# A change to a kernel

A Trainium2 kernel in Tile for eight cores. Each change is traced through the code before it is run; then its result is given, and at the end why.

## The inputs

From the reference program:

~~~python
kernel_name = 'mk_audio_tower_d1_tok_audfeat1024_r4_910d22'
~~~

The reference program's inputs, by name, type and shape, before any split over the cores:

~~~text
x: bfloat16 [32, 250, 256]
L0_tok_ln_gamma: bfloat16 [512]
L0_tok_ln_beta: bfloat16 [512]
L0_tok_W: bfloat16 [256, 512]
L0_tok_b: bfloat16 [256]
L0_attn_W_q: bfloat16 [256, 256]
L0_attn_W_k: bfloat16 [256, 256]
L0_attn_W_v: bfloat16 [256, 256]
L0_attn_b_q: bfloat16 [256]
L0_attn_b_k: bfloat16 [256]
L0_attn_b_v: bfloat16 [256]
L0_ffn_shared_up: bfloat16 [1024, 256]
L0_ffn_shared_gate: bfloat16 [1024, 256]
L0_ffn_shared_down: bfloat16 [256, 1024]
L0_ffn_routed_up: bfloat16 [7, 1024, 256]
L0_ffn_routed_gate: bfloat16 [7, 1024, 256]
L0_ffn_routed_down: bfloat16 [7, 256, 1024]
L0_ffn_router_w: bfloat16 [7, 256]
~~~

## The kernel

This version passes the check below.

~~~python
from concourse import bass, mybir
from concourse.dve_ops import TENSOR_TENSOR_REDUCE
from concourse.masks import make_identity
F32 = mybir.dt.float32
BF = mybir.dt.bfloat16
F16 = mybir.dt.float16
I32 = mybir.dt.int32
ACT = mybir.ActivationFunctionType
ALU = mybir.AluOpType
AX = mybir.AxisListType
CORES = ("core_a", "core_b", "hbm")
NB, T, D, FI, E, DFF = 4, 125, 256, 512, 7, 1024
TOK = NB * T
SL = 2 * TOK
GROUP = [list(range(8))]
GROUPS = [[7], [0, 1], [2, 3, 4], [5, 6]]
def input_shard_spec():
    return {
        "x": (CORES, None, None),
        "L0_ffn_shared_gate": (CORES, None),
        "L0_ffn_shared_up": (CORES, None),
        "L0_ffn_shared_down": (None, CORES),
        "L0_ffn_routed_gate": (None, CORES, None),
        "L0_ffn_routed_up": (None, CORES, None),
        "L0_ffn_routed_down": (None, None, CORES),
    }
def two(ap):
    return ap.rearrange("p (j t) -> p j t", j=2)
def kernel(tc, ins, outs):
    nc = tc.nc
    with (
        tc.sbuf_pool(name="const", bufs=1) as cp,
        tc.sbuf_pool(name="work", bufs=2) as wp,
        tc.psum_pool(name="psum", bufs=1) as pp,
    ):
        k = Kernel(tc, nc, ins, outs[0], cp, wp, pp)
        with tc.manual_schedule(engines={nc.tensor.engine, nc.scalar.engine, nc.vector.engine, nc.gpsimd.engine}):
            with tc.sbuf_pool(name="early", bufs=1) as ep:
                k.front(ep)
            with tc.sbuf_pool(name="late", bufs=1, reuse_waits="tile") as lp:
                k.ffn(lp)
class Kernel:
    def __init__(self, tc, nc, ins, out, cp, wp, pp):
        self.tc, self.nc, self.ins, self.out = tc, nc, ins, out
        self.cp, self.wp, self.pp = cp, wp, pp
    def bank(self, shape, dt, tag="g"):
        return self.pp.tile(shape, dt, name=tag, tag=tag, bufs=4 if tag == "g" else 2)
    def front(self, ep):
        nc, ins, cp, wp, tc = self.nc, self.ins, self.cp, self.wp, self.tc
        zero = ep.tile([128, 512], BF, name="zero")
        nc.vector.memset(zero[:], 0.0)
        xt = ep.tile([T, NB, FI], BF, name="xt")
        wtok = ep.tile([128, 2, FI], BF, name="wtok")
        for b in range(NB):
            nc.sync.dma_start(out=xt[:, b, :], in_=ins["x"][b].rearrange("(t r) c -> t (r c)", r=2))
        gb = cp.tile([8, 128], BF, name="gb")
        rows = cp.tile([16, 128], BF, name="rows")
        nc.scalar.dma_start(out=gb[0:4, :], in_=ins["L0_tok_ln_gamma"].rearrange("(c p) -> c p", p=128))
        nc.scalar.dma_start(out=gb[4:8, :], in_=ins["L0_tok_ln_beta"].rearrange("(c p) -> c p", p=128))
        nc.scalar.dma_start(out=wtok[:], in_=ins["L0_tok_W"].rearrange("(k p) f -> p k f", p=128))
        nc.scalar.preload_act_table_set("natural_log_exp_and_others")
        ident = self.ident = cp.tile([128, 128], BF, name="ident")
        make_identity(nc, ident[:])
        eps = cp.tile([128, 1], F32, name="eps")
        nc.gpsimd.memset(eps[:], 1e-5)
        ones = cp.tile([1, 128], BF, name="ones")
        nc.gpsimd.memset(ones[:], 1.0)
        btok = cp.tile([1, D], BF, name="btok")
        nc.gpsimd.dma_start(out=btok[:], in_=ins["L0_tok_b"].rearrange("(o d) -> o d", o=1))
        nc.gpsimd.dma_start(out=rows[0:2, :], in_=ins["L0_attn_b_q"].rearrange("(c p) -> c p", p=128))
        nc.gpsimd.dma_start(out=rows[2:16, :], in_=ins["L0_ffn_router_w"].rearrange("e (c p) -> (e c) p", p=128))
        bv = cp.tile([T, D], BF, name="bv")
        nc.gpsimd.dma_start(out=bv[:], in_=ins["L0_attn_b_v"].rearrange("(o d) -> o d", o=1).broadcast_to([T, D]))
        wq = ep.tile([128, 2, D], BF, name="wq")
        wk = ep.tile([128, 2, D], BF, name="wk")
        wv = ep.tile([128, 2, D], BF, name="wv")
        gn = ep.tile([128, 8, D], BF, name="gn")
        un = ep.tile([128, 8, D], BF, name="un")
        dn = ep.tile([128, 2, 8, 128], BF, name="dn")
        nc.sync.dma_start(out=gn[:, 7, :], in_=ins["L0_ffn_shared_gate"][:, :])
        nc.sync.dma_start(out=un[:, 7, :], in_=ins["L0_ffn_shared_up"][:, :])
        nc.sync.dma_start(out=dn[:, :, 7, :], in_=ins["L0_ffn_shared_down"].rearrange("(k p) f -> p k f", p=128))
        nc.sync.dma_start(out=wq[:], in_=ins["L0_attn_W_q"].rearrange("(k p) f -> p k f", p=128))
        nc.sync.dma_start(out=wk[:], in_=ins["L0_attn_W_k"].rearrange("(k p) f -> p k f", p=128))
        nc.sync.dma_start(out=wv[:], in_=ins["L0_attn_W_v"].rearrange("(k p) f -> p k f", p=128))
        for a, b in ((0, 2), (2, 7)):
            nc.sync.dma_start(out=gn[:, a:b, :], in_=ins["L0_ffn_routed_gate"][a:b].rearrange("e p h -> p e h"))
            nc.sync.dma_start(out=un[:, a:b, :], in_=ins["L0_ffn_routed_up"][a:b].rearrange("e p h -> p e h"))
            for k in range(2):
                nc.sync.dma_start(out=dn[:, k, a:b, :], in_=ins["L0_ffn_routed_down"][a:b, k * 128:(k + 1) * 128, :].rearrange("e p f -> p e f"))
        mine = self.mine = [ep.tile([128, len(g), 768], BF, name=f"mine{i}") for i, g in enumerate(GROUPS)]
        full = self.full = [cp.tile([128, 8, len(g), 768], BF, name=f"full{i}") for i, g in enumerate(GROUPS)]
        self.w = {e: full[i][:, :, j, :] for i, g in enumerate(GROUPS) for j, e in enumerate(g)}
        self.nw = 0
        def warm(n):
            junk = self.pp.tile([128, 512], F32, name="junk", tag=f"acc{self.nw % 2}")
            self.nw += 1
            for _ in range(n):
                nc.tensor.matmul(junk[:], zero[:, 0:128], zero[:], start=True, stop=True)
        halves = []
        def wtrans(e):
            i, j = next((i, g.index(e)) for i, g in enumerate(GROUPS) if e in g)
            p = self.pp.tile([128, 768], BF, name="wt", tag=f"acc{self.nw % 2}")
            self.nw += 1
            for k in range(2):
                nc.tensor.transpose(p[:, k * 128:(k + 1) * 128], gn[:, e, k * 128:(k + 1) * 128], ident[:])
            for k in range(2):
                nc.tensor.transpose(p[:, 256 + k * 128:256 + (k + 1) * 128], un[:, e, k * 128:(k + 1) * 128], ident[:])
            for k in range(2):
                nc.tensor.transpose(p[:, 512 + k * 128:512 + (k + 1) * 128], dn[:, k, e, :], ident[:])
            for h in range(2):
                halves.append(lambda h=h: nc.scalar.copy(mine[i][:, j, h * 384:(h + 1) * 384], p[:, h * 384:(h + 1) * 384]))
        def evac(n=1):
            for _ in range(n):
                halves.pop(0)()
        def stats(src, mv, j, name):
            st = wp.tile([T, 6], F32, name=name + "st")
            nc.vector.bn_stats(st[:], src)
            return lambda: nc.vector.bn_aggr(mv[:, j, :], st[:])
        def rsqrt(mv, name):
            r = wp.tile([T, 2], F32, name=name + "rs")
            nc.scalar.activation(r[:], mv[:, :, 1], ACT.Ln, bias=eps[0:T, :])
            nc.scalar.activation(r[:], r[:], ACT.Exp, scale=-0.5)
            return r
        def normalise(dst, src, mv, r, j):
            nc.vector.tensor_scalar(dst, src, mv[:, j, 0:1], r[:, j:j + 1], ALU.subtract, ALU.mult)
        h1 = self.h2 = cp.tile([T, NB, D], F32, name="h1")
        hnT = ep.tile([128, 2, TOK], BF, name="hnT")
        xn = [ep.tile([T, 2, FI], BF, name=f"xn{g}") for g in range(2)]
        hn = [x[:, :, 0:D] for x in xn]
        xnT = [ep.tile([128, 4, 2, T], BF, name=f"xnT{g}") for g in range(2)]
        mv1 = [wp.tile([T, 2, 2], F32, name=f"mv1{g}") for g in range(2)]
        mv2 = [wp.tile([T, 2, 2], F32, name=f"mv2{g}") for g in range(2)]
        mv3 = [wp.tile([T, 2, 2], F32, name=f"mv3{g}") for g in range(2)]
        wtT = ep.tile([128, 4, D], BF, name="wtT")
        wtg = ep.tile([128, 4, D], BF, name="wtg")
        colf = cp.tile([128, 4], F32, name="colf")
        colb = cp.tile([128, 4], BF, name="colb")
        brow = cp.tile([1, D], BF, name="brow")
        S = [slice(2 * g * T, (2 * g + 2) * T) for g in range(2)]
        B2 = [slice(2 * g, 2 * g + 2) for g in range(2)]
        def x_transpose(g, j):
            p = self.bank([128, 4, T + 1], BF)
            for c in range(4):
                nc.tensor.transpose(p[:, c, 0:T], xn[g][:, j, c * 128:(c + 1) * 128], ident[0:T, 0:T])
            return lambda: (nc.scalar.copy if j else nc.vector.tensor_copy)(xnT[g][:, :, j, :], p[:, :, 0:T])
        def project(g, j):
            q = self.bank([T, D], F32)
            for c in range(4):
                nc.tensor.matmul(q[:], xnT[g][:, c, j, :], wtg[:, c, :], start=(c == 0), stop=False)
            nc.tensor.matmul(q[:], ones[:, 0:T], brow[:], start=False, stop=True)
            return lambda: nc.scalar.activation(h1[:, 2 * g + j, :], q[:], ACT.Relu)
        def hn_transpose(g):
            p = self.bank([128, 2, 2, T + 1], BF)
            for c in range(2):
                for j in range(2):
                    nc.tensor.transpose(p[:, c, j, 0:T], hn[g][:, j, c * 128:(c + 1) * 128], ident[0:T, 0:T])
            nc.vector.tensor_copy(hnT[:, :, S[g]].rearrange("p c (j t) -> p c j t", j=2), p[:, :, :, 0:T])
        qT = ep.tile([128, 2, TOK], BF, name="qT")
        kT = ep.tile([128, 2, TOK], BF, name="kT")
        bqs = cp.tile([128, 2], BF, name="bqs")
        rwt = cp.tile([128, 14], BF, name="rwt")
        self.rw = rwt[:].rearrange("p (e c) -> p c e", c=2)
        vt = ep.tile([T, NB, D], BF, name="vt")
        pe = ep.tile([T, NB, T], BF, name="pe")
        peT = ep.tile([T, NB, T], BF, name="peT")
        nmax = cp.tile([T, NB], F32, name="nmax")
        rinv = cp.tile([T, NB], F32, name="rinv")
        onec = cp.tile([128, 1], BF, name="onec")
        nc.gpsimd.memset(onec[:], 1.0)
        hn3 = self.hn3 = cp.tile([T, NB, D], F16, name="hn3")
        hn3T = self.hn3T = cp.tile([128, 2, TOK], BF, name="hn3T")
        ident16 = self.ident16 = cp.tile([128, 128], F16, name="ident16")
        nc.gpsimd.tensor_copy(ident16[:], ident[:])
        def qk(g):
            pk = self.bank([128, 2, 2 * T], F32)
            pq = self.bank([128, 2, 2 * T], F32)
            for p, w in ((pk, wk), (pq, wq)):
                for m in range(2):
                    for k in range(2):
                        nc.tensor.matmul(p[:, m, :], w[:, k, m * 128:(m + 1) * 128], hnT[:, k, S[g]], start=(k == 0), stop=(k == 1))
            nc.scalar.copy(kT[:, :, S[g]], pk[:])
            return lambda: nc.vector.tensor_scalar(qT[:, :, S[g]], pq[:], 0.0625, None, ALU.mult)
        def values(g):
            p = self.bank([T, 2, D], F32, "m")
            for j in range(2):
                b = 2 * g + j
                for k in range(2):
                    nc.tensor.matmul(p[:, j, :], hnT[:, k, b * T:(b + 1) * T], wv[:, k, :], start=(k == 0), stop=(k == 1))
            return lambda: nc.scalar.copy(vt[:, B2[g], :], p[:])
        def scores(g):
            sp = self.bank([T, 2, T], F32)
            for j in range(2):
                b = 2 * g + j
                kb = slice(b * T, (b + 1) * T)
                for k in range(2):
                    nc.tensor.matmul(sp[:, j, :], bqs[:, k:k + 1].broadcast_to([128, T]), kT[:, k, kb], start=(k == 0), stop=False)
                for k in range(2):
                    nc.tensor.matmul(sp[:, j, :], qT[:, k, kb], kT[:, k, kb], start=False, stop=(k == 1))
            return sp
        def rowmax(g, sp):
            nc.vector.tensor_reduce(nmax[:, B2[g]], sp[:], axis=AX.X, op=ALU.max, negate=True)
            for j in range(2):
                b = 2 * g + j
                nc.scalar.activation(pe[:, b, :], sp[:, j, :], ACT.Exp, bias=nmax[:, b:b + 1])
        def probs(g):
            p = self.bank([T, 2, T + 1], BF)
            for j in range(2):
                nc.tensor.transpose(p[:, j, 0:T], pe[:, 2 * g + j, :], ident[0:T, 0:T])
            nc.vector.tensor_copy(peT[:, B2[g], :], p[:, :, 0:T])
        def attend(g):
            z = self.bank([T, 2], F32, "m")
            p = self.bank([T, 2, D], F32)
            for j in range(2):
                nc.tensor.matmul(z[:, j:j + 1], peT[:, 2 * g + j, :], onec[0:T, :], start=True, stop=True)
            for j in range(2):
                b = 2 * g + j
                nc.tensor.matmul(p[:, j, :], peT[:, b, :], vt[:, b, :], start=True, stop=True)
            nc.vector.reciprocal(rinv[:, B2[g]], z[:])
            for j in range(2):
                b = 2 * g + j
                nc.vector.scalar_tensor_tensor(h1[:, b, :], p[:, j, :], rinv[:, b:b + 1], h1[:, b, :], ALU.mult, ALU.add)
        def stats3(g):
            fs = [stats(h1[:, 2 * g + j, :], mv3[g], j, "c") for j in range(2)]
            for f in fs:
                f()
            return rsqrt(mv3[g], "c")
        def ln3(g, r):
            for j in range(2):
                b = 2 * g + j
                normalise(hn3[:, b, :], h1[:, b, :], mv3[g], r, j)
        def hn3_transpose(g):
            p = self.bank([128, 2, 2, T + 1], F16)
            for j in range(2):
                for c in range(2):
                    nc.tensor.transpose(p[:, c, j, 0:T], hn3[:, 2 * g + j, c * 128:(c + 1) * 128], ident16[0:T, 0:T])
            nc.vector.tensor_copy(hn3T[:, :, S[g]].rearrange("p c (j t) -> p c j t", j=2), p[:, :, :, 0:T])
        gather = tc.collective(replica_groups=GROUP, shared_outs=[f[:] for f in full], sems=len(GROUPS))
        cc = gather.__enter__()
        def send(i):
            cc.remote_dma_broadcast_einops(full[i][:], mine[i][:], remote_sem=cc.sems[i], repeat="R p e f -> S p R e f")
        warm(8)
        rp = self.bank([128, 8], BF, "m")
        nc.tensor.transpose(rp[:], gb[:], ident[0:8, 0:8])
        a0 = stats(xt[:, 0, :], mv1[0], 0, "a")
        a1 = stats(xt[:, 1, :], mv1[0], 1, "a")
        a0()
        a1()
        r = rsqrt(mv1[0], "a")
        a0 = stats(xt[:, 2, :], mv1[1], 0, "a")
        nc.vector.tensor_copy(colf[:], rp[:, 0:4])
        nc.vector.tensor_copy(colb[:], rp[:, 4:8])
        for j in range(2):
            normalise(xn[0][:, j, :], xt[:, j, :], mv1[0], r, j)
        a0()
        for h in range(2):
            p = self.bank([128, 2, D], BF)
            for c in range(2):
                for k in range(2):
                    nc.tensor.transpose(p[:, c, k * 128:(k + 1) * 128], wtok[:, k, (2 * h + c) * 128:(2 * h + c + 1) * 128], ident[:])
            nc.scalar.copy(wtT[:, 2 * h:2 * h + 2, :], p[:])
        a1 = stats(xt[:, 3, :], mv1[1], 1, "a")
        a1()
        t0 = x_transpose(0, 0)
        t1 = x_transpose(0, 1)
        warm(2)
        for c in range(4):
            (nc.vector if c % 2 else nc.gpsimd).tensor_scalar(wtg[:, c, :], wtT[:, c, :], colf[:, c:c + 1], None, ALU.mult)
        t0()
        r = rsqrt(mv1[1], "a")
        t1()
        for j in range(2):
            normalise(xn[1][:, j, :], xt[:, 2 + j, :], mv1[1], r, j)
        bp = self.bank([1, D], F32, "m")
        nc.tensor.matmul(bp[:], ones[:, 0:1], btok[:], start=True, stop=False)
        for c in range(4):
            nc.tensor.matmul(bp[:], colb[:, c:c + 1], wtT[:, c, :], start=False, stop=(c == 3))
        nc.scalar.copy(brow[:], bp[:])
        u0 = project(0, 0)
        u1 = project(0, 1)
        t0 = x_transpose(1, 0)
        t1 = x_transpose(1, 1)
        u0()
        t0()
        u1()
        t1()
        a0 = stats(h1[:, 0, :], mv2[0], 0, "b")
        a1 = stats(h1[:, 1, :], mv2[0], 1, "b")
        a0()
        a1()
        wtrans(7)
        u0 = project(1, 0)
        u1 = project(1, 1)
        r = rsqrt(mv2[0], "b")
        u0()
        u1()
        for j in range(2):
            normalise(hn[0][:, j, :], h1[:, j, :], mv2[0], r, j)
        a0 = stats(h1[:, 2, :], mv2[1], 0, "b")
        a1 = stats(h1[:, 3, :], mv2[1], 1, "b")
        a0()
        a1()
        evac(2)
        send(0)
        wtrans(0)
        rp = self.bank([128, 16], BF, "m")
        nc.tensor.transpose(rp[:], rows[:], ident[0:16, 0:16])
        hn_transpose(0)
        nc.vector.tensor_scalar(bqs[:], rp[:, 0:2], 0.0625, None, ALU.mult)
        nc.vector.tensor_copy(rwt[:], rp[:, 2:16])
        r = rsqrt(mv2[1], "b")
        for j in range(2):
            normalise(hn[1][:, j, :], h1[:, 2 + j, :], mv2[1], r, j)
        evac(1)
        q0 = qk(0)
        q0()
        v0 = values(0)
        hn_transpose(1)
        v0()
        wtrans(1)
        for b in range(NB):
            nc.gpsimd.tensor_add(h1[:, b, :], h1[:, b, :], bv[:])
        sp0 = scores(0)
        rowmax(0, sp0)
        q1 = qk(1)
        q1()
        v1 = values(1)
        evac(1)
        probs(0)
        evac(1)
        sp1 = scores(1)
        rowmax(1, sp1)
        v1()
        evac(1)
        send(1)
        wtrans(2)
        attend(0)
        evac(1)
        wtrans(3)
        probs(1)
        r0 = stats3(0)
        evac(1)
        attend(1)
        wtrans(4)
        evac(1)
        ln3(0, r0)
        r1 = stats3(1)
        evac(1)
        nc.scalar.preload_act_table_set("silu_and_others")
        hn3_transpose(0)
        wtrans(5)
        ln3(1, r1)
        evac(2)
        hn3_transpose(1)
        evac(2)
        self.router()
        wtrans(6)
        evac(2)
        send(2)
        send(3)
        for i in range(len(GROUPS)):
            cc.wait_inc(cc.sems[i], 16, acquire=[full[i][:]])
        gather.__exit__(None, None, None)
    def router(self):
        nc, cp = self.nc, self.cp
        lp = self.bank([T, NB, E], F32, "m")
        for b in range(NB):
            for k in range(2):
                nc.tensor.matmul(lp[:, b, :], self.hn3T[:, k, b * T:(b + 1) * T], self.rw[:, k, :], start=(k == 0), stop=(k == 1))
        iot = cp.tile([T, 2, NB, E], F32, name="iot")
        nc.gpsimd.iota(iot[:], pattern=[[0, 2], [0, NB], [1, E]], base=0, channel_multiplier=0, allow_small_or_imprecise_dtypes=True)
        lg = cp.tile([T, NB, 8], F32, name="lg")
        nc.gpsimd.memset(lg[:, :, E:], -3.0e38)
        nc.vector.tensor_copy(lg[:, :, 0:E], lp[:])
        mx = cp.tile([T, NB, 8], F32, name="mx")
        ix = cp.tile([T, NB, 8], mybir.dt.uint32, name="ix")
        for b in range(NB):
            nc.vector.max(mx[:, b, :], lg[:, b, :])
        for b in range(NB):
            nc.vector.max_index(ix[:, b, :], mx[:, b, :], lg[:, b, :])
        top = ix[:, :, 0:2].rearrange("p b i -> p i b").unsqueeze(3).broadcast_to([T, 2, NB, E])
        oh = self.oh = cp.tile([T, 2, NB, E], F32, name="oh")
        lt = cp.tile([T, 2, NB, E], F32, name="lt")
        mk = self.mk = cp.tile([T, NB, E], BF, name="mk")
        cm = self.cm = cp.tile([T, NB, E], BF, name="cm")
        nc.vector.tensor_tensor(oh[:], iot[:], top, ALU.is_equal)
        nc.vector.tensor_tensor(lt[:], iot[:], top, ALU.is_gt)
        nc.vector.tensor_tensor(mk[:], oh[:, 0], oh[:, 1], ALU.add)
        nc.vector.tensor_tensor(cm[:], lt[:, 0], lt[:, 1], ALU.add)
        ld = self.ld = cp.tile([T, NB, E], F32, name="ld")
        nc.vector.tensor_tensor(ld[:], lg[:, :, 0:E], mx[:, :, 0:1].broadcast_to([T, NB, E]), ALU.subtract)
        self.th = cp.tile([T, NB, E], F32, name="th")
    def slots_pe(self):
        nc = self.nc
        mk, cm = self.mk, self.cm
        sl = self.sl = self.bank([T, NB, E], F32, "m")
        nc.tensor.matmul(sl[:], self.upper[0:T, 0:T], mk[:], start=True, stop=False)
        for b in range(3):
            nc.tensor.matmul(sl[:, b + 1:, :], self.allone[0:T, 0:T], mk[:, b:b + 1, :].broadcast_to([T, 3 - b, E]), start=False, stop=False, skip_group_check=True)
        for b in range(NB):
            nc.tensor.matmul(sl[:], self.allone[0:T, 0:T], cm[:, b:b + 1, :].broadcast_to([T, NB, E]), start=False, stop=(b == 3))
        cn = self.cn = self.bank([T, 2, E], F32, "m")
        for i, src in enumerate((mk, cm)):
            for b in range(NB):
                nc.tensor.matmul(cn[:, i, :], self.allone[0:T, 0:T], src[:, b, :], start=(b == 0), stop=(b == 3))
    def ffn(self, lp):
        tc, nc, cp, wp, pp = self.tc, self.nc, self.cp, self.wp, self.pp
        allone = self.allone = cp.tile([128, 128], BF, name="allone")
        nc.gpsimd.memset(allone[:], 1.0)
        upper = self.upper = cp.tile([128, 128], BF, name="upper")
        nc.gpsimd.affine_select(upper[:], allone[:], pattern=[[1, 128]], compare_op=ALU.is_gt, fill=0.0, base=0, channel_multiplier=-1)
        slots16 = cp.tile([T, SL], F16, name="slots16")
        nc.gpsimd.iota(slots16[:], pattern=[[1, SL]], base=0, channel_multiplier=0, allow_small_or_imprecise_dtypes=True)
        slotid = cp.tile([T, 8], F32, name="slotid")
        nc.gpsimd.iota(slotid[:], pattern=[[T, 8]], base=0, channel_multiplier=1, allow_small_or_imprecise_dtypes=True)
        xg = cp.tile([128, 2, SL + TOK], BF, name="xg")
        nc.gpsimd.memset(xg[:, :, SL:], 0.0)
        yt = [cp.tile([128, 2, TOK], BF, name=f"yt{i}") for i in range(2)]
        for t in yt:
            nc.gpsimd.memset(t[:], 0.0)
        acc = [pp.tile([T, 2, D], F32, name=f"acc{g}", tag=f"acc{g}") for g in range(2)]
        P = cp.tile([T, NB, SL], F16, name="P")
        s12 = cp.tile([T, 2, NB], F32, name="s12")
        cnt = cp.tile([1, 2, 8], I32, name="cnt")
        rng = cp.tile([T, 2, E], F32, name="rng")
        hbufs = [cp.tile([128, 8, TOK], BF, name="hs0"), lp.tile([128, 8, TOK], BF, name="hs1")]
        def slots_dve():
            nc.vector.memset(cnt[:], 1)
            tmp = cp.tile([T, 2, NB, E], F32, name="tmp")
            nc.vector.tensor_tensor(tmp[:], self.oh[:], self.sl[:].unsqueeze(1).broadcast_to([T, 2, NB, E]), ALU.mult)
            nc.vector.reduce_sum(s12[:], tmp[:], axis=AX.X)
            nc.vector.tensor_scalar(cnt[:, 0, 0:E], self.cn[0:1, 0, :], 1.0, None, ALU.max)
            nc.vector.tensor_copy(cnt[:, 1, 0:E], self.cn[0:1, 1, :])
            nc.vector.tensor_copy(rng[:, 0, :], self.cn[:, 1, :])
            nc.vector.tensor_tensor(rng[:, 1, :], self.cn[:, 0, :], rng[:, 0, :], ALU.add)
        pq = [wp.tile([T, TOK], F16, name=f"pq{i}", bufs=1) for i in range(2)]
        def build_p(h, b):
            c = slice(h * TOK, (h + 1) * TOK)
            q = pq[b % 2]
            nc.vector.tensor_scalar(q[:], slots16[:, c], s12[:, 0, b:b + 1], None, ALU.is_equal)
            nc.vector.tensor_scalar(P[:, b, c], slots16[:, c], s12[:, 1, b:b + 1], None, ALU.is_equal)
            if b % 2:
                for x in (b - 1, b):
                    nc.vector.tensor_tensor(P[:, x, c], P[:, x, c], pq[x % 2][:], ALU.add)
        def dispatch(h):
            for d in range(2):
                p = self.bank([128, TOK], F32, "m")
                for b in range(NB):
                    nc.tensor.matmul(p[:], self.hn3[:, b, d * 128:(d + 1) * 128], P[:, b, h * TOK:(h + 1) * TOK], start=(b == 0), stop=(b == 3))
                nc.scalar.copy(xg[:, d, h * TOK:(h + 1) * TOK], p[:])
        w = self.w[7]
        hs = hbufs[0]
        def sgate(r):
            g = self.bank([128, TOK], F32)
            u = self.bank([128, TOK], F32)
            for k in range(2):
                nc.tensor.matmul(g[:], w[:, r, k * 128:(k + 1) * 128], self.hn3T[:, k, :], start=(k == 0), stop=(k == 1))
            for k in range(2):
                nc.tensor.matmul(u[:], w[:, r, 256 + k * 128:256 + (k + 1) * 128], self.hn3T[:, k, :], start=(k == 0), stop=(k == 1))
            s = wp.tile([128, TOK], BF, name="s")
            v = wp.tile([128, TOK], BF, name="v")
            nc.scalar.activation(s[:], g[:], ACT.Silu)
            nc.scalar.copy(v[:], u[:])
            nc.vector.tensor_tensor(hs[:, r, :], s[:], v[:], ALU.mult)
        def sdown(r):
            for b in range(NB):
                nc.tensor.matmul(acc[b // 2][:, b % 2, :], hs[:, r, b * T:(b + 1) * T], w[:, r, 512:768],
                                 start=(r == 0 and b % 2 == 0), stop=False, skip_group_check=True)
        why = "counts and offsets of a 500-token top-2 dispatch, clamped to at least 1 when written"
        def load_regs(eng, row, lo, hi):
            return nc.values_load_multi_w_load_instructions(
                cnt[0:1, row, :], engines=[eng.engine], min_val=lo, max_val=hi, skip_runtime_bounds_check_because=why)[1]
        def widths(eng):
            ns = load_regs(eng, 0, 1, TOK)
            for i in range(0, 8, 4):
                eng.move_shape([eng.shape_register(e) for e in range(i, i + 4)], [[(1, ns[e]), (1, 1), (1, 1), (1, 1)] for e in range(i, i + 4)])
        pieces = [(h, b) for h in range(2) for b in range(NB)]
        for r in range(10):
            if r < 8:
                sgate(r)
            if r == 0:
                nc.scalar.activation(self.th[:], self.ld[:], ACT.Tanh, scale=0.5)
            if r == 1:
                self.slots_pe()
                slots_dve()
            if r >= 1 and pieces:
                build_p(*pieces.pop(0))
            if r == 4:
                widths(nc.tensor)
            if r == 5:
                widths(nc.scalar)
            if r == 6:
                dispatch(0)
            if r >= 2:
                sdown(r - 2)
        widths(nc.vector)
        offv = load_regs(nc.vector, 1, 0, SL)
        def dyn(eng, e, ap):
            return ap.shape_from_register(eng.shape_register(e))
        W = cp.tile([T, NB, E], F16, name="W")
        ws = cp.tile([T, 8], F32, name="ws")
        em = cp.tile([T, 8, E], F32, name="em")
        def weight_ops():
            v = nc.vector
            ex = cp.tile([T, NB, E], F32, name="ex")
            den = cp.tile([T, NB, E], F32, name="den")
            zs = cp.tile([T, NB], F32, name="zs")
            ts = cp.tile([T, NB], F32, name="ts")
            em2 = cp.tile([T, 8, E], F32, name="em2")
            sid = slotid[:].unsqueeze(2).broadcast_to([T, 8, E])
            return [
                lambda: v.tensor_scalar(den[:], self.th[:], -1.0, 1.0, ALU.mult, ALU.add),
                lambda: v.reciprocal(den[:], den[:]),
                lambda: v.scalar_tensor_tensor(ex[:], self.th[:], 1.0, den[:], ALU.add, ALU.mult),
                lambda: v.reduce_sum(zs[:], ex[:], axis=AX.X),
                lambda: v.tensor_tensor(ex[:], ex[:], self.mk[:], ALU.mult),
                lambda: v.reduce_sum(ts[:], ex[:], axis=AX.X),
                lambda: v.scalar_tensor_tensor(ts[:], zs[:], 1e-9, ts[:], ALU.mult, ALU.add),
                lambda: v.reciprocal(ts[:], ts[:]),
                lambda: v.tensor_tensor(W[:], ex[:], ts[:].unsqueeze(2).broadcast_to([T, NB, E]), ALU.mult),
                lambda: v.tensor_tensor(em[:], sid, rng[:, 0:1, :].broadcast_to([T, 8, E]), ALU.is_ge),
                lambda: v.tensor_tensor(em2[:], sid, rng[:, 1:2, :].broadcast_to([T, 8, E]), ALU.is_lt),
                lambda: v.tensor_tensor(em[:], em[:], em2[:], ALU.mult),
            ]
        def block(s):
            p = self.bank([T, TOK + E], F32)
            for b in range(NB):
                one = P[:, b, s * T:(s + 1) * T]
                nc.tensor.matmul(p[:, b * T:(b + 1) * T], one, self.ident16[0:T, 0:T], start=True, stop=True, skip_group_check=True)
            for b in range(NB):
                one = P[:, b, s * T:(s + 1) * T]
                nc.tensor.matmul(p[:, TOK:], one, W[:, b, :], start=(b == 0), stop=(b == 3), skip_group_check=True)
            nc.scalar.copy(cs[:, s, :], p[:, 0:TOK])
            nc.vector.tensor_tensor(em[:, s, :], p[:, TOK:], em[:, s, :], ALU.mult)
            nc.vector.reduce_sum(ws[:, s:s + 1], em[:, s, :], axis=AX.X)
        ya = lp.tile([128, 2, SL + TOK], BF, name="ya")
        ys = lp.tile([T, 8, D], BF, name="ys")
        cs = lp.tile([T, 8, TOK], BF, name="cs")
        xes, hss, ms = {}, {}, {}
        def fetch(e):
            xes[e] = wp.tile([128, 2, TOK], BF, name="xe")
            nc.vector.tensor_copy(xes[e][:], xg[:, :, 0:TOK] if e == 0 else xg[:, :, bass.ds(offv[e], TOK)])
        def rgate(e, r):
            pe = lambda ap: dyn(nc.tensor, e, ap)
            w, x = self.w[e], xes[e]
            if r == 0:
                hss[e] = hbufs[(e + 1) % 2]
            g = self.bank([128, TOK], F32)
            u = self.bank([128, TOK], F32)
            for k in range(2):
                nc.tensor.matmul(pe(g[:]), w[:, r, k * 128:(k + 1) * 128], pe(x[:, k, :]), start=(k == 0), stop=(k == 1))
            for k in range(2):
                nc.tensor.matmul(pe(u[:]), w[:, r, 256 + k * 128:256 + (k + 1) * 128], pe(x[:, k, :]), start=(k == 0), stop=(k == 1))
            s = wp.tile([128, TOK], BF, name="s")
            nc.scalar.activation(dyn(nc.scalar, e, s[:]), dyn(nc.scalar, e, g[:]), ACT.Silu)
            dv = lambda ap: dyn(nc.vector, e, ap)
            nc.vector.custom_op(TENSOR_TENSOR_REDUCE, out=dv(hss[e][:, r, :]), in0=dv(u[:]), in1=dv(s[:]), s0=0.0, s1=1.0)
        def rdown(e, r):
            pe = lambda ap: dyn(nc.tensor, e, ap)
            w = self.w[e]
            if r == 0:
                ms[e] = [self.bank([128, TOK], F32, "m") for c in range(2)]
            for c in range(2):
                nc.tensor.matmul(pe(ms[e][c][:]), w[:, r, 512 + c * 128:512 + (c + 1) * 128], pe(hss[e][:, r, :]), start=(r == 0), stop=(r == 7))
            if r == 7:
                y = yt[e % 2]
                for c in range(2):
                    nc.scalar.activation(dyn(nc.scalar, e, y[:, c, :]), dyn(nc.scalar, e, ms[e][c][:]), ACT.Copy)
                nc.vector.tensor_copy(ya[:, :, bass.ds(offv[e], TOK)], y[:])
        def slots_major(s):
            p = self.bank([T, D], BF)
            for c in range(2):
                nc.tensor.transpose(p[:, c * 128:(c + 1) * 128], ya[:, c, s * T:(s + 1) * T], self.ident[:])
            if s % 2:
                nc.vector.tensor_scalar(ys[:, s, :], p[:], ws[:, s:s + 1], None, ALU.mult)
            else:
                nc.scalar.activation(ys[:, s, :], p[:], ACT.Copy, scale=ws[:, s:s + 1])
        fetch(0)
        dispatch(1)
        pending = []
        wops = weight_ops()
        when = [(2, 1), (2, 4), (2, 7), (3, 2), (3, 5), (4, 1), (4, 4), (4, 7)]
        for e in range(E):
            for r in range(8):
                rgate(e, r)
                if (e, r) == (0, 2):
                    fetch(1)
                if r == 2 and 1 <= e < E - 1:
                    fetch(e + 1)
                if wops:
                    wops.pop(0)()
                if (e, r) in when:
                    block(when.index((e, r)))
                if e == 6 and r >= 4:
                    slots_major(r - 4)
                pending.append((e, r))
                while len(pending) > (3 if pending[0][1] == 0 else 2):
                    rdown(*pending.pop(0))
        for x in pending:
            rdown(*x)
        def add_block(b, s):
            nc.tensor.matmul(acc[b // 2][:, b % 2, :], cs[:, s, b * T:(b + 1) * T], ys[:, s, :], start=False, stop=(s == 7), skip_group_check=True)
        for s in range(4):
            for b in range(NB):
                add_block(b, s)
        for s in range(4, 8):
            slots_major(s)
        fin = [lp.tile([T, 2, D], BF, name=f"fin{g}") for g in range(2)]
        allf = [lp.tile([T, 8, 2, D], BF, name=f"allf{g}") for g in range(2)]
        for g in range(2):
            for s in range(4, 8):
                for j in range(2):
                    add_block(2 * g + j, s)
            nc.vector.tensor_tensor(fin[g][:], acc[g][:], self.h2[:, 2 * g:2 * g + 2, :], ALU.add)
        with tc.collective(replica_groups=GROUP, shared_outs=[a[:] for a in allf], sems=2) as cc:
            for g in range(2):
                cc.remote_dma_broadcast_einops(allf[g][:], fin[g][:], remote_sem=cc.sems[g], repeat="R p b f -> S p R b f")
            for g in range(2):
                cc.wait_inc(cc.sems[g], 16, acquire=[allf[g][:]])
        o = self.out.rearrange("(r g b) t d -> g t r b d", r=8, g=2)
        for g in range(2):
            for r in range(8):
                (nc.sync if r % 2 else nc.scalar).dma_start(out=o[g][:, r], in_=allf[g][:, r])
~~~

## The check

Each version is built for the chip and then run in the instruction-level simulator with its race detector on. The run must end, and the outputs must be finite and agree with the reference within bounds. A version can fail by a data race, a semaphore race, a deadlock, NaN or inf, wrong values, a read of memory that it has not written, or a refusal by the build. The simulator fills memory that was never written with NaN and refuses most reads of bytes that still belong to an earlier tile. Tile gives a tile its slot at its first write; tiles of one tag take their slots in the order in which the code first writes them, while other ready work may be reordered; a deadlock over slots is found when the kernel is built.

## Change 1, to the kernel above

~~~diff
--- before.py
+++ after.py
@@ -444,10 +444,16 @@
                     nc.vector.tensor_tensor(P[:, x, c], P[:, x, c], pq[x % 2][:], ALU.add)
         def dispatch(h):
             for d in range(2):
-                p = self.bank([128, TOK], F32, "m")
+                p = next_bank([128, TOK], F32) if h else self.bank([128, TOK], F32, "m")
                 for b in range(NB):
                     nc.tensor.matmul(p[:], self.hn3[:, b, d * 128:(d + 1) * 128], P[:, b, h * TOK:(h + 1) * TOK], start=(b == 0), stop=(b == 3))
                 nc.scalar.copy(xg[:, d, h * TOK:(h + 1) * TOK], p[:])
+        ring = []
+        def next_bank(shape, dt):
+            ring.append(0)
+            i = (len(ring) - 1) % 6
+            return self.bank(shape, dt) if i < 4 or self.last else pp.tile(shape, dt, name="ga", tag=f"acc{i - 4}")
+        self.last = False
         w = self.w[7]
         hs = hbufs[0]
         def sgate(r):
@@ -465,7 +471,7 @@
         def sdown(r):
             for b in range(NB):
                 nc.tensor.matmul(acc[b // 2][:, b % 2, :], hs[:, r, b * T:(b + 1) * T], w[:, r, 512:768],
-                                 start=(r == 0 and b % 2 == 0), stop=False, skip_group_check=True)
+                                 start=(r == 0 and b % 2 == 0), stop=(r == 7), skip_group_check=True)
         why = "counts and offsets of a 500-token top-2 dispatch, clamped to at least 1 when written"
         def load_regs(eng, row, lo, hi):
             return nc.values_load_multi_w_load_instructions(
@@ -475,7 +481,7 @@
             for i in range(0, 8, 4):
                 eng.move_shape([eng.shape_register(e) for e in range(i, i + 4)], [[(1, ns[e]), (1, 1), (1, 1), (1, 1)] for e in range(i, i + 4)])
         pieces = [(h, b) for h in range(2) for b in range(NB)]
-        for r in range(10):
+        for r in range(9):
             if r < 8:
                 sgate(r)
             if r == 0:
@@ -491,10 +497,11 @@
                 widths(nc.scalar)
             if r == 6:
                 dispatch(0)
-            if r >= 2:
+            if r == 7:
+                widths(nc.vector)
+                offv = load_regs(nc.vector, 1, 0, SL)
+            if 2 <= r < 8:
                 sdown(r - 2)
-        widths(nc.vector)
-        offv = load_regs(nc.vector, 1, 0, SL)
         def dyn(eng, e, ap):
             return ap.shape_from_register(eng.shape_register(e))
         W = cp.tile([T, NB, E], F16, name="W")
@@ -523,7 +530,7 @@
                 lambda: v.tensor_tensor(em[:], em[:], em2[:], ALU.mult),
             ]
         def block(s):
-            p = self.bank([T, TOK + E], F32)
+            p = next_bank([T, TOK + E], F32)
             for b in range(NB):
                 one = P[:, b, s * T:(s + 1) * T]
                 nc.tensor.matmul(p[:, b * T:(b + 1) * T], one, self.ident16[0:T, 0:T], start=True, stop=True, skip_group_check=True)
@@ -531,8 +538,9 @@
                 one = P[:, b, s * T:(s + 1) * T]
                 nc.tensor.matmul(p[:, TOK:], one, W[:, b, :], start=(b == 0), stop=(b == 3), skip_group_check=True)
             nc.scalar.copy(cs[:, s, :], p[:, 0:TOK])
-            nc.vector.tensor_tensor(em[:, s, :], p[:, TOK:], em[:, s, :], ALU.mult)
-            nc.vector.reduce_sum(ws[:, s:s + 1], em[:, s, :], axis=AX.X)
+            wops.append(lambda: nc.vector.tensor_tensor(em[:, s, :], p[:, TOK:], em[:, s, :], ALU.mult))
+            if s == 7:
+                wops.append(lambda: nc.vector.reduce_sum(ws[:], em[:], axis=AX.X))
         ya = lp.tile([128, 2, SL + TOK], BF, name="ya")
         ys = lp.tile([T, 8, D], BF, name="ys")
         cs = lp.tile([T, 8, TOK], BF, name="cs")
@@ -545,8 +553,8 @@
             w, x = self.w[e], xes[e]
             if r == 0:
                 hss[e] = hbufs[(e + 1) % 2]
-            g = self.bank([128, TOK], F32)
-            u = self.bank([128, TOK], F32)
+            g = next_bank([128, TOK], F32)
+            u = next_bank([128, TOK], F32)
             for k in range(2):
                 nc.tensor.matmul(pe(g[:]), w[:, r, k * 128:(k + 1) * 128], pe(x[:, k, :]), start=(k == 0), stop=(k == 1))
             for k in range(2):
@@ -575,19 +583,26 @@
                 nc.vector.tensor_scalar(ys[:, s, :], p[:], ws[:, s:s + 1], None, ALU.mult)
             else:
                 nc.scalar.activation(ys[:, s, :], p[:], ACT.Copy, scale=ws[:, s:s + 1])
-        fetch(0)
-        dispatch(1)
         pending = []
         wops = weight_ops()
         when = [(2, 1), (2, 4), (2, 7), (3, 2), (3, 5), (4, 1), (4, 4), (4, 7)]
+        fetch(0)
         for e in range(E):
+            self.last = e == E - 1
             for r in range(8):
                 rgate(e, r)
-                if (e, r) == (0, 2):
+                if e == 0 and r < 2:
+                    sdown(6 + r)
+                    if r == 1:
+                        for g in range(2):
+                            nc.vector.tensor_tensor(self.h2[:, 2 * g:2 * g + 2, :], acc[g][:], self.h2[:, 2 * g:2 * g + 2, :], ALU.add)
+                if (e, r) == (0, 4):
+                    dispatch(1)
+                if (e, r) == (0, 6):
                     fetch(1)
                 if r == 2 and 1 <= e < E - 1:
                     fetch(e + 1)
-                if wops:
+                if wops and e:
                     wops.pop(0)()
                 if (e, r) in when:
                     block(when.index((e, r)))
@@ -599,7 +614,8 @@
         for x in pending:
             rdown(*x)
         def add_block(b, s):
-            nc.tensor.matmul(acc[b // 2][:, b % 2, :], cs[:, s, b * T:(b + 1) * T], ys[:, s, :], start=False, stop=(s == 7), skip_group_check=True)
+            nc.tensor.matmul(acc[b // 2][:, b % 2, :], cs[:, s, b * T:(b + 1) * T], ys[:, s, :], start=(s == 0 and b % 2 == 0), stop=(s == 7), skip_group_check=True)
+        acc = [pp.tile([T, 2, D], F32, name=f"sum{g}", tag=f"acc{g}") for g in range(2)]
         for s in range(4):
             for b in range(NB):
                 add_block(b, s)
~~~

### Trace

1. The hunks, in diff order.
   - `dispatch`: for h=1 the output moves from tag `m` to `next_bank`.
   - `next_bank`: counts calls mod 6. Positions 0-3 give tag `g` (4 slots), and 4-5 give tags `acc0`/`acc1` (1 slot each) unless `self.last`.
   - `sdown`: `stop=(r == 7)`.
   - Shared loop: 9 trips, with `widths(nc.vector)` and `offv` at r=7 and only `sdown(0..5)` inside.
   - `block`: ring bank. The `em` multiply is queued in `wops`, and one `reduce_sum` covers all of `em`.
   - `rgate`: g and u come from the ring.
   - Expert loop: `sdown(6)`, `sdown(7)`, an add of `acc` into `h2`, `dispatch(1)` at (0,4), `fetch(1)` at (0,6), and `wops` only for e≥1.
   - `add_block`: a new start flag on new `acc` tiles named `sum0`/`sum1`.

2. PSUM space. Tags `g` 4, `m` 2, `acc0` 1 and `acc1` 1 make 8 banks, as before. The largest ring tile is `[T, TOK+E]` F32: 507×4 = 2028 bytes, under 2048. Expert tiles take 2000 bytes. Each fits a bank.

3. Shared loop. `pieces` has 8 entries, popped at r=1..8, so all of `P` is built in nine trips. `sdown(r-2)` runs for r=2..7, giving 0..5. `sdown(6+r)` at e=0 adds 6 and 7. All eight contributions exist, once each. `hs` is `hbufs[0]`; expert 0 writes `hbufs[1]`, and expert 1 overwrites `hbufs[0]` only at (1,0). No h data is lost.

4. Registers. `cnt` is written by `slots_dve()` at r=1, while the Vector loads now come at r=7. `build_p(1,3)` at r=8 uses no shape register, so early setting does not alter its width. `offv` is assigned before `fetch(1)`, its first user.

5. Does a ring tile take `acc0` while the shared sum is in it? Calls 0,1 serve (0,0) and 2,3 serve (0,1). `sdown(7)` and both h2 adds follow rgate(0,1). Calls 4,5 at (0,2) are the first on `acc0`/`acc1`. Their slots depend on the h2 adds, which follow TTR(0,1) on Vector and need only the earlier `sdown(7)` on PE. No cycle arises there.

6. The h2 add reads one PSUM tensor and one SBUF tensor, and writes SBUF F32. The Trainium skill (PSUM) allows at most one PSUM tensor input on VectorE, so it is legal. In-place output has the same index as its input. The final `fin = acc + h2` then adds the routed sum once.

7. Written bits. In `sdown`, b=0 and b=2 start at r=0; b=1 and b=3 overwrite because their bits were cleared. For the new sum tiles, `add_block(0,0)` starts bank acc0, `add_block(1,0)` overwrites the other 256 columns, and b=2,3 do the same in acc1. No later start occurs, as s>0 gives False. By the skill's PSUM page, a start clears the bank's bits and the next unflagged matmul overwrites there. This removes the stale-data suspicion.

8. dispatch(1). By (0,4), ten calls have been made (0..9), so it takes 10 and 11: positions 4 and 5, tags acc0 and acc1. Their former tiles, g/u of (0,2), are read at (0,2). `ms[0]` holds both `m` slots from `rdown(0,0)` at (0,3), and dispatch(1) does not touch them. Its ScalarE copies fill xg 500..999. `fetch(1)` at (0,6) reads up to column 1499 at the limit; the tail was memset. Tile carries the cross-engine dependency. `fetch(0)` reads only columns 0..499.

9. The queue of weight ops has 12 entries. e=1 pops 0..7; (2,0) pops 8, which writes W. (2,1) pops 9, then block(0) reads W. (2,2) and (2,3) pop 10 and 11, completing the masks. Block(0)'s multiply is number 12, popped at (2,4), after the masks. Later blocks at (2,4),(2,7),(3,2),(3,5),(4,1),(4,4) have their multiply at the next trip. Block 7 is queued at (4,7): multiply at (5,0), reduction at (5,1). `slots_major(0)` first reads ws at (6,4). The reduction of [T,8,E] over X yields [T,8]. Each lambda captures its own call's `s` and `p`.

10. Can a deferred read deadlock a bank? Calls before block(0): 18 in e=0, 16 in e=1, four in (2,0) and (2,1). So block(0) is call 38, position 2, tag g. Following: 39 g, 40 acc0, 41 acc1, 42 g, 43 g, 44 g. Call 44 is u of (2,4), before the pop that reads tile 38. The g tiles are thus 38, 39, 42, 43, 44: five against four slots.
    If call 44 had to take tile 38's slot, PE would wait for Vector's multiply, which sits behind TTR(2,4), which needs u: a cycle. But slots are allocated from a free pool, and each tile's release depends on its own accessors. Tile 39 was read by Silu at (2,2), and tile 42 by TTR at (2,3). Either slot is free or will be through earlier work, so call 44 need not wait on 38. Strict rotation would give the cycle; a free pool does not. The free-pool description favours no cycle, with some risk left over.

11. The same question for one-slot tags. Block(1) is call 45 (g). Block(2) is call 52, position 4, acc0: its multiply is popped at (3,0) after calls 53 and 54, positions 5 and 0. The next acc0 user is call 58 at (3,2). Block(3) is 59, acc1: popped at (3,3) after calls 60 and 61; the next acc1 is 65. Block(4) is 66, position 0, tag g. Blocks 5 to 7 likewise see two calls before the pop, never six. The one-slot tags do not cycle.

12. Last expert. `self.last` sends rgate(6,*) to g, with `slots_major` also on g. Those reads are immediate. `acc0`/`acc1` drain their expert-5 tiles, and `sum` tiles take the slots at `add_block`. `sdown` looks up `acc` at call time and is never called after the rebinding; `add_block` then sees the new list.

13. Bank sharing between engines: a block tile is read by ScalarE (`cs` copy) and VectorE (multiply). Tile serialises same-bank pairs within a tensor, so deferral adds no concurrent access. Dynamic-width ring tiles are written and read at the same expert width, so columns past it are never read.

14. Weighing. Values, flags, masks and lifetimes agree. The riskiest new access is the late Vector read `p[:, TOK:]` of block(0) at (2,4), across five g tiles. It is closed by the Silu read of tile 39 at (2,2), which frees a slot before call 44. If slots rotated strictly, the first failure would be a build-time deadlock. The forecast is a pass, with that deadlock as the main alternative.

Verdict before the run: it passes the check (chance of passing: 70 in 100).

### Result

The version passed the check.

## Why change 1 passed

A near version deadlocked:

~~~text
concourse.bass_interp.DeadlockException: Deadlock detected!
Tile m_954 (needed by I-955, InstMatmult from kernel.py::449) is waiting for a slot of tag 'm' (without tag= or offset=, a tile's tag is its name) of pool 'psum' (bufs=2); all of that tag's slots are held by m_939, m_940.
If the tiles on a line above must be live at the same time, raise bufs= for their tag or give some of them another tag.
Core 0, ins I-956, InstMatmult from kernel.py::449 deadlocked waiting for instruction I-955, InstMatmult from kernel.py::449 to start in instruction I-956
[cut]
~~~

From that version to this one:

~~~diff
--- before.py
+++ after.py
@@ -445,5 +445,5 @@
         def dispatch(h):
             for d in range(2):
-                p = self.bank([128, TOK], F32, "m")
+                p = next_bank([128, TOK], F32) if h else self.bank([128, TOK], F32, "m")
                 for b in range(NB):
                     nc.tensor.matmul(p[:], self.hn3[:, b, d * 128:(d + 1) * 128], P[:, b, h * TOK:(h + 1) * TOK], start=(b == 0), stop=(b == 3))
~~~

`dispatch(1)` now runs at `(0, 4)`, in the middle of expert 0. At `(0, 3)` the `pending` loop has already run `rdown(0, 0)`, whose `ms[e] = [self.bank([128, TOK], F32, "m") for c in range(2)]` takes both slots of tag `m`. They come free only after the `r == 7` copies, which need matmuls that TensorE issues after the dispatch.

The near version kept `p = self.bank([128, TOK], F32, "m")` there. Its message has `m_954`, needed by matmul I-955, waiting on tag `m` with `bufs=2`, both held by `m_939`, `m_940`. The message does not say which code made them, but line 449 is the matmul in `dispatch`, and the last two `m` tiles that the code writes before `dispatch(1)` are the two of `ms[0]`. The rule comes from the code and the message: a matmul may not wait for a slot whose release needs later matmuls of the same in-order stream.

`next_bank([128, TOK], F32) if h else ...` keeps this version right. Ten ring calls precede it, so the dispatch takes calls 10 and 11, positions 4 and 5, tags `acc0` and `acc1`. Their last tiles are g and u of `(0, 2)`, whose readers, the Silu and the custom op, are issued earlier. In the first kernel `dispatch(1)` stood after `fetch(0)`, before any `rdown`, so nothing of `ms` held `m`.

On a chip. No chip run of this version is shown, and a pass in the simulator leaves that open.

The trace in hindsight. The forecast was right. Step 8 decided it: `ms[0]` holds both `m` slots from `(0, 3)`, and calls 10 and 11 land on `acc0`/`acc1`. The counts 38, 44, 45, 52, 59 and 66 recount correctly.

Step 10 left open how a slot is picked among five g tiles and four slots. The pass settles for this build that call 44 does not have to wait for tile 38. That step rested on the free-pool description, and step 14 named this as the riskiest access. It did not mention the `m` tag, where the near version actually broke.

To carry over. When a block that allocates PSUM tiles moves into a software-pipelined loop, list the tiles of its tag that are live at the new position, and, if they leave too few slots free, check that the release of enough of them needs no instruction issued later on the engine that would wait.
